# A change to a kernel

A Trainium2 kernel in raw Bass. Each change is traced through the code before it is run; then its result is given, and at the end why.

## The inputs

The reference program's inputs, by name, type and shape:

~~~text
x: float32 [1250, 512]
src: int32 [20000]
dst: int32 [20000]
L0_gnn_Wq: float32 [2, 512, 512]
L0_gnn_bq: float32 [2, 512]
L0_gnn_Wk: float32 [2, 512, 512]
L0_gnn_Wv: float32 [2, 512, 512]
L0_gnn_Wo: float32 [2, 512, 512]
L0_gnn_bo: float32 [2, 512]
L0_gnn_W1: float32 [2, 256, 512]
L0_gnn_b1: float32 [2, 256]
L0_gnn_W2: float32 [2, 512, 256]
L0_gnn_b2: float32 [2, 512]
L0_gnn_g1: float32 [2, 512]
L0_gnn_beta1: float32 [2, 512]
L0_gnn_g2: float32 [2, 512]
L0_gnn_beta2: float32 [2, 512]
L0_gnn_ln_g: float32 [512]
L0_gnn_ln_b: float32 [512]
L0_ffn_and_w1: float32 [160, 160]
L0_ffn_and_b1: float32 [160]
L0_ffn_and_w2: float32 [160, 160]
L0_ffn_and_b2: float32 [160]
L0_ffn_or_w1: float32 [160, 160]
L0_ffn_or_b1: float32 [160]
L0_ffn_or_w2: float32 [160, 160]
L0_ffn_or_b2: float32 [160]
L0_ffn_xor_w1: float32 [160, 160]
L0_ffn_xor_b1: float32 [160]
L0_ffn_xor_w2: float32 [160, 160]
L0_ffn_xor_b2: float32 [160]
~~~

## The kernel

This version passes the check below. Parts that the changes do not touch are left out, as marked.

~~~python
import concourse.bass as bass
from concourse import mybir
from concourse.alu_op_type import AluOpType as ALU
from contextlib import ExitStack
import numpy as np
F32 = mybir.dt.float32
F32R = mybir.dt.float32r
BF16 = mybir.dt.bfloat16
F16 = mybir.dt.float16
I32 = mybir.dt.int32
ACT = mybir.ActivationFunctionType
AX = mybir.AxisListType
ds = bass.ds
N, D, H, F, LAYERS, E = 1250, 512, 8, 256, 2, 20000
# ... lines 15 to 17 left out
NT = 125
TILES = N // NT
DC = D // P
# ... lines 21 to 26 left out
GROUP = 2
GN = GROUP * NT
GROUPS = TILES // GROUP
# ... lines 30 to 34 left out
OPS = ("and", "or", "xor")
ROUND = 2.0 ** 23
PARTS_X = (slice(0, 6), slice(6, TILES))
LOADS_X = tuple(slice(i, i + 2) for i in range(0, TILES, 2))
SPREAD = (slice(0, 120), slice(120, NT))
def gnn_ffn(nc, x, src, dst, gnn, ffn, out):
    ctx = ExitStack()
    with ctx:
        def sem(name):
            return ctx.enter_context(nc.semaphore(name))
# ... lines 45 to 76 left out
        bias_d = nc.dram_tensor("edge_bias", [N, N], F32, kind="Internal").ap()
        v_d = nc.dram_tensor("values", [N, D], F32, kind="Internal").ap()
# ... lines 79 to 138 left out
        wk_in = sem("wk_in")
        x_in = [sem(f"x_in{k}") for k in range(len(LOADS_X))]
        e_in, consts, e_float, e_turned, hits_ready, hits_turned = (sem(s) for s in (
            "e_in", "consts", "e_float", "e_turned", "hits_ready", "hits_turned"))
        reach_ready, span_turned, table_ready, ln_moment, ln_asked, ln_root, ln_scale = (sem(s) for s in (
            "reach_ready", "span_turned", "table_ready", "ln_moment", "ln_asked", "ln_root", "ln_scale"))
        h_ready, h_turned, h_hi_ready, h_kept, h_reduced, h_split = (sem(s) for s in (
            "h_ready", "h_turned", "h_hi_ready", "h_kept", "h_reduced", "h_split"))
        minus_ready = sem("minus_ready")
        onehots_ready, onehot_used, counts_ready = (sem(s) for s in ("onehots_ready", "onehot_used", "counts_ready"))
        more_ready, log_ready, bias_ready, res_stored, step0 = (sem(s) for s in (
            "more_ready", "log_ready", "bias_ready", "res_stored", "step0"))
        bias_stored = [sem("bias_stored0"), sem("bias_stored1")]
        shift_in, x_shifted = (sem(s) for s in ("shift_in", "x_shifted"))
        shifted_stored = [sem("shifted_stored0"), sem("shifted_stored1")]
        turn = {k: sem("turn_" + k) for k in ("pe", "dve", "act", "pool", "sp")}
# ... lines 155 to 157 left out
        def shift(ops, tiles):
            rows = xs[:, tiles, :]
            every = shift_all[:, :].rearrange("p (a d) -> p a d", a=1).to_broadcast([NT, tiles.stop - tiles.start, D])
            return ops.tensor_tensor(rows, rows, every, ALU.add)
        def spans_of(engine, j, n=1):
            _, values = nc.values_load_multi_w_load_instructions(
                table[0:1, ds(j, n), :].rearrange("p j a -> p (j a)"), engines=[engine.engine], min_val=0, max_val=TILES * EDGE_TILES)
            return [(nc.s_assert_within(values[3 * i], 0, EDGE_TILES - 1),
                     nc.s_assert_within(values[3 * i + 1], 2, EDGE_TILES // RING + 1),
                     values[3 * i + 2]) for i in range(n)]
        WT_AT = (("RL", 16384), ("RL", 0), ("RP", 0))
        wt_hi = [place(f"wt_hi{r}", [P, DC, D], F32R, region, at_) for r, (region, at_) in enumerate(WT_AT)]
        wt_lo = [place(f"wt_lo{r}", [P, DC, D], F32R, region, at_ + 8192) for r, (region, at_) in enumerate(WT_AT)]
        k_lo = [place(f"k_lo{i}", [P, N], F32R, "RL", 32768 + 5024 * i) for i in range(2)]
        w_nat = [dict(wq=place("wq_nat0", [P, DC, D], F32, "R8"), wv=place("wv_nat0", [P, DC, D], F32, "R8"),
                      wk=place("wk_nat0", [P, DC, D], F32, "R8")),
                 dict(wq=place("wq_nat1", [P, DC, D], F32, "R8"), wv=place("wv_nat1", [P, DC, D], F32, "RP", 10240),
                      wk=place("wk_nat1", [P, DC, D], F32, "RV", 2048))]
        k_stack = place("k_stack", [P, H * N], F32R, "R2")
        q_t = place("q_t", [P, DC, N], F32, "R3")
        v_stage = place("v_stage", [NT, TILES, D], F32, "RA")
        scores_bias = place("scores_bias", [NT, TILES, N], F32, "RL")
        probs = place("probs", [NT, 4, N], F32, "RP")
        probs_t = place("probs_t", [NT, 2, 2, TILES, GN], F32, "R1")
        v_pair = place("v_pair", [NT, 2, TILES, 2 * DH], F32, "RV")
        q_split = place("q_split", [P, 2, GN], F32R, "R8")
        q_stack = place("q_stack", [P, 2, 2, 2, GN], F32R, "R8", 2016)
        attn = place("attn", [P, DC, N], F32, "RA")
        a_hi = place("a_hi", [P, DC, N], F32R, "R1")
        a_lo = place("a_lo", [P, DC, N], F32R, "R1", 20000)
        wo_hi, wo_lo = (place(f"wo_{s}", [P, DC, D], F32R, "RL", 8192 * i) for i, s in enumerate(("hi", "lo")))
        w1_hi, w1_lo = (place(f"w1_{s}", [P, DC, F], F32R, "RL", 16384 + 4096 * i) for i, s in enumerate(("hi", "lo")))
        w2_hi, w2_lo = (place(f"w2_{s}", [P, FC, D], F32R, "RL", 24576 + 4096 * i) for i, s in enumerate(("hi", "lo")))
        wo_nat = place("wo_nat", [P, DC, D], F32, "R2")
        w1_nat = place("w1_nat", [P, FC, D], F32, "R2", 8192)
        w2_nat = place("w2_nat", [P, DC, F], F32, "R2", 12288)
        resid = place("resid", [P, DC, N], F32, "R3")
        t1 = place("t1", [P, DC, N], F32, "RP")
        h1_hi = place("h1_hi", [P, DC, N], F32R, "R2")
        h1_lo = place("h1_lo", [P, DC, N], F32R, "R2", 20000)
        r_full = place("r_full", [P, FC, N], F32, "R8")
        r_hi = place("r_hi", [P, FC, N], F32R, "R3")
        r_lo = place("r_lo", [P, FC, N], F32R, "R3", 10016)
        proj = {k: sem("p_" + k) for k in ("wq", "wv", "vec", "bias_q", "filled", "hi", "done", "copied")}
        k_stored = [sem("k_stored0"), sem("k_stored1")]
        v_stored = sem("v_stored")
        bias_in = [sem(f"bias_in{g}") for g in range(GROUPS)]
        v_in = [sem("v_in0"), sem("v_in1")]
        q_in = [sem("q_in0"), sem("q_in1")]
        att = {k: sem("a_" + k) for k in ("q_hi", "q_split", "s_ready", "s_free", "peak", "neg_peak", "exp", "mass", "inv", "probs",
                                          "t_ready", "t_free0", "t_free1", "o_ready", "o_free")}
        oph = {k: sem("o_" + k) for k in ("wo", "w1", "w2", "res", "filled", "hi", "done", "a_hi", "a_lo", "asked", "root",
                                          "t_done", "h1_hi", "h1_lo", "h1_lo_last", "r_hi", "r_lo0", "r_lo1", "h_hi", "h_lo", "h_lo_last", "g_done", "step")}
        def clear(engine, sems):
            for s in sems:
                engine.sem_clear(s)
        def weight(w, c):
            return w.rearrange("l (c p) i -> p (l c) i", p=P)
        def products(kind, chunks):
            return [(kind, c, n) for c in chunks for n in range(3)]
        def turns(kind):
            return [(kind, i) for i in range(DC)]
        V_JOBS, Q_JOBS, K_JOBS = [("v", i) for i in range(TILES)], products("q", range(DC)), products("k", range(DC))
        Q_FIRST = [("q", c, n) for n in range(3) for c in range(DC)]
        JOBS = (turns("wq") + Q_FIRST[:10] + turns("wv") + Q_FIRST[10:] + V_JOBS + turns("wk") + K_JOBS,
                K_JOBS[0:8] + turns("wv") + K_JOBS[8:] + V_JOBS[0:6] + turns("wq") + V_JOBS[6:] + Q_JOBS)
        RING_OF = (dict(wq=0, wv=1, wk=2), dict(wk=1, wv=0, wq=2))
        BANKS = ((3, 3, 6, 7, 3, 4, 5, 3, 6, 7, 3, 6) + tuple((4, 5, 7, 3, 6)[i % 5] for i in range(len(JOBS[0]) - 11)),
                 tuple((t + 2) % 8 for t in range(len(JOBS[1]) + 1)))
        K_WAVE = 8
        SPLIT = ("wk", "wq", "wv", "k")
        GAP_TURNS = {0: (0, 1), 1: (2,), 2: (3,), 3: (4,)}
        GAP_REDUCES = {1: (0, 1), 2: (2,), 3: (3,), 4: (4,)}
        GAP_ENDS = (1, 4, 7, 11, 18, 22, 25, 28, 34, len(JOBS[0]))
        LOWER_FIRST = {2: 1, 5: 2, 6: 2, 8: 3, 12: 4}
        TURN_AFTER = {3: (2, 3), 4: (5, 6)}
        def gap_jobs(j):
            return range(GAP_ENDS[j - 1] if j else 0, GAP_ENDS[j])
        def split_count(layer, t):
# ... lines 237 to 276 left out
        def projected(act, layer, t):
            job, bank = JOBS[layer][t], pb[:, bank_of(layer, t), :]
            act.wait_ge(proj["filled"], t + 1)
            if job[0] == "k":
                c, (s0, sn) = job[1], CHUNKS[job[2]]
                for half in range(2):
                    own, s = slice(half * DH, half * DH + DH), (2 * c + half) * N + s0
# ... lines 284 to 291 left out
            elif job[0] == "v":
# ... lines 293 to 298 left out
                nc.scalar.activation(v_stage[:, job[1], :], bank[0:NT, :], ACT.Copy).then_inc(proj["copied"], 1)
            else:
                nc.scalar.activation(wt_hi[RING_OF[layer][job[0]]][:, job[1], :], bank, ACT.Copy).then_inc(proj["hi"], 1)
        def reduced(dve, layer, t):
            job, bank = JOBS[layer][t], pb[:, bank_of(layer, t), :]
            dve.wait_ge(proj["hi"], split_count(layer, t + 1))
            if job[0] == "k":
                c, (s0, sn) = job[1], CHUNKS[job[2]]
                if not job[2] and c >= 2:
                    dve.wait_ge(k_stored[c % 2], 32 * (c // 2))
                if not job[2] and layer == 0 and c < 2:
                    for k in range(2):
                        dve.wait_ge(bias_stored[k], 32 * (TILES // 2))
                for half in range(2):
                    own, s = slice(half * DH, half * DH + DH), (2 * c + half) * N + s0
                    op = nc.vector.tensor_tensor(k_lo[c % 2][own, s0:s0 + sn], bank[own, 0:sn], f32(k_stack[own, s:s + sn]), ALU.subtract)
            else:
                r = RING_OF[layer][job[0]]
                op = nc.vector.tensor_tensor(wt_lo[r][:, job[1], :], bank, f32(wt_hi[r][:, job[1], :]), ALU.subtract)
            op.then_inc(proj["done"], 1)
        def scaled_bias(dve):
            dve.wait_ge(proj["vec"], 128)
            nc.vector.tensor_scalar(bq_scaled[:, :], vec[:, BQ:BQ + DC], float(DH) ** -0.5, None, ALU.mult).then_inc(proj["bias_q"], 1)
        def vectors(sp, layer):
            for name, col, n in (("bq", BQ, DC), ("bo", BO, DC), ("b2", B2, DC), ("g1", G1, DC), ("beta1", BE1, DC),
                                 ("g2", G2, DC), ("beta2", BE2, DC), ("b1", B1, FC)):
                with nc.allow_non_contiguous_dma("one column per 128 features"):
                    sp.dma_start(vec[:, col:col + n],
                                 gnn[name].rearrange("l (c p) -> p (l c)", p=P)[:, layer * n:(layer + 1) * n]).then_inc(proj["vec"], 16)
        def k_stacked(sp, layer, c):
            sp.wait_ge(proj["done"], split_count(layer, JOBS[layer].index(("k", c, 2)) + 1))
            for half in range(2):
# ... lines 331 to 349 stand in the diff
        UNITS = 4 * PASSES
        PARTS = ((0, 4), (4, 4), (8, 2))
        T_LAG, PV_LAG = 3, 7
        PV_BATCHES = {0: range(0, TILES), 2: range(TILES, 2 * TILES)}
        SLOTS = 4 * (PASSES - 1) + PV_LAG + max(PV_BATCHES) + 1
        part_engine = (0, 1, 0)
        def unit(u):
            n, k = divmod(u, 4)
            return n, k % 2, k // 2
        def freed(e, parts):
            return sum(part_engine[t % 3] == e for t in range(parts))
        def q_in_at(n):
            return 64 * (n // 2 + 1) + 1
        def bring(e, u, copy, parts):
            for i, (j0, jn) in enumerate(PARTS):
                if part_engine[i] == e and (j0, jn) in parts:
                    n, half, tile = unit(u)
                    copy(3 * u + i, probs_t[:, n % 2, half, j0:j0 + jn, tile * NT:(tile + 1) * NT],
                         pb[0:NT, 5 + (3 * u + i) % 2, 0:jn * NT].rearrange("p (j n) -> p j n", j=jn))
        def split(pool, n):
            c, g = divmod(n, GROUPS)
            if n >= 1:
                pool.wait_ge(q_in[(n - 1) % 2], q_in_at(n - 1))
            qv = q_t[:, c, g * GN:(g + 1) * GN]
            nc.gpsimd.tensor_copy(q_split[:, 0, :], qv).then_inc(att["q_hi"], 1)
            pool.wait_ge(att["q_hi"], n + 1)
            nc.gpsimd.tensor_tensor(q_split[:, 1, :], qv, f32(q_split[:, 0, :]), ALU.subtract).then_inc(att["q_split"], 1)
        def stacked(sp, n):
            sp.wait_ge(att["q_split"], n + 1)
            if n >= 2:
                sp.wait_ge(att["s_free"], 5 + 12 * (n - 1))
            for half in range(2):
                own = slice(half * DH, half * DH + DH)
                for to in (slice(0, DH), slice(DH, 2 * DH)):
                    sp.dma_start(f32(q_stack[to, n % 2, half, :, :]), f32(q_split[own, :, :])).then_inc(q_in[n % 2], 16)
        ROWS = 2 * TILES
        NF = len(ROWS_GE) + 1
# ... lines 387 to 396 left out
        OWN = slice(4, 9)
# ... lines 398 to 435 left out
        fin = {k: sem("f_" + k) for k in ("x0", "x1", "gain", "cleared", "w", "w_split", "w_all", "consts", "factors", "t2_act", "t2_dve",
# ... lines 437 to 439 left out
        def part(k):
            return slice(SPANS[k][0], SPANS[k][-1] + 1)
        def rows_of(k):
            return slice(2 * SPANS[k][0], 2 * (SPANS[k][-1] + 1))
        with nc.Block(no_gpsimd_drain=True) as block:
            @block.sync
            def _(sp):
# ... lines 447 to 449 left out
                for k, tiles in enumerate(LOADS_X):
                    for rows in SPREAD:
                        sp.dma_start(xs[rows, tiles, :], xv[rows, tiles, :]).then_inc(x_in[k], 16)
# ... lines 453 to 455 left out
                bv = bias_d.rearrange("(t p) s -> p t s", p=NT)
                def bias_out(j):
                    sp.wait_ge(bias_ready, j + 1)
                    for rows in SPREAD:
                        sp.dma_start(bv[rows, j:j + 1, :], bias_row[rows, j % 2:j % 2 + 1, :]).then_inc(bias_stored[j % 2], 16)
                def shifted(k):
                    sp.wait_ge(x_shifted, 2 - k)
                    for rows in SPREAD:
                        sp.dma_start(shifted_d.rearrange("(t p) d -> p t d", p=NT)[rows, PARTS_X[k], :],
                                     xs[rows, PARTS_X[k], :]).then_inc(shifted_stored[k], 16)
                def residual(j0, j1):
                    sp.wait_ge(h_kept, j1)
                    cols = slice(j0 * NT, j1 * NT)
                    for c in range(0, DC, 2):
                        sp.dma_start(res_d[:, c:c + 2, cols], t2[:, c:c + 2, cols]).then_inc(res_stored, 16)
                def turned_out(name):
                    sp.wait_ge(proj["filled"], JOBS[0].index((name, DC - 1)) + 1)
                bias_out(0)
                turned_out("wq")
                sp.dma_start(w_nat[0]["wv"][:, :, :], weight(gnn["Wv"], DC)[:, 0:DC, :]).then_inc(proj["wv"], 16)
                bias_out(1)
                bias_out(2)
                residual(0, 8)
                bias_out(3)
                residual(8, TILES)
                shifted(1)
                bias_out(4)
                shifted(0)
                turned_out("wv")
                sp.dma_start(w_nat[0]["wk"][:, :, :], weight(gnn["Wk"], DC)[:, 0:DC, :]).then_inc(wk_in, 16)
                for j in range(5, TILES - 1):
                    bias_out(j)
                for s in q_in:
                    sp.sem_inc(s, 1)
                sp.wait_ge(proj["copied"], len(V_JOBS) + len(Q_JOBS))
# ... lines 491 to 501 stand in the diff
                nc.gpsimd.memset(eye[:, :], 0.0).then_inc(turn["pool"], 1)
                pool.wait_ge(turn["pool"], 1)
                nc.gpsimd.affine_select(out=eye[:, :], in_=eye[:, :], compare_op=ALU.not_equal, fill=1.0,
                                        base=0, pattern=[[-1, P]], channel_multiplier=1).then_inc(turn["pool"], 1)
                pool.wait_ge(turn["pool"], 2)
                nc.gpsimd.tensor_copy(ident_r[:, :], eye[:, :]).then_inc(consts, 1)
                nc.gpsimd.tensor_scalar(minus_ident[:, :], eye[:, :], -1.0, 1.0, ALU.mult, ALU.mult).then_inc(minus_ready, 1)
                nc.gpsimd.iota(tile_lo[:, :], [[NT, TILES]], base=0, channel_multiplier=0,
                               allow_small_or_imprecise_dtypes=True).then_inc(consts, 1)
                nc.gpsimd.iota(tile_hi[:, :], [[NT, TILES]], base=NT, channel_multiplier=0,
                               allow_small_or_imprecise_dtypes=True).then_inc(consts, 1)
                nc.gpsimd.iota(from_front[:, :], [[1, 2]], base=1, channel_multiplier=2,
                               allow_small_or_imprecise_dtypes=True).then_inc(consts, 1)
                nc.gpsimd.iota(from_back[:, :], [[-1, 2]], base=EDGE_TILES, channel_multiplier=-2,
                               allow_small_or_imprecise_dtypes=True).then_inc(consts, 1)
                nc.gpsimd.memset(e_col[:, :, :], -1.0).then_inc(consts, 1)
                nc.gpsimd.iota(iota[:, :], [[1, N]], base=0, channel_multiplier=0,
                               allow_small_or_imprecise_dtypes=True).then_inc(consts, 1)
                nc.gpsimd.memset(minus_one[:, :], -1.0).then_inc(consts, 1)
                nc.gpsimd.memset(one_row[:, :], 1.0).then_inc(consts, 1)
                nc.gpsimd.memset(zero_row[:, :], 0.0).then_inc(consts, 1)
                nc.gpsimd.memset(log_bias[:, :], 1.0).then_inc(consts, 1)
                nc.gpsimd.memset(peak[:, :, :], FLOOR).then_inc(consts, 1)
                pool.wait_ge(proj["copied"], len(V_JOBS) + len(Q_JOBS))
                pool.wait_ge(proj["filled"], JOBS[0].index(("wk", DC - 1)) + 1)
                for n in range(2):
                    split(pool, n)
            @block.scalar
            def _(act):
                def turned(jj, b):
# ... lines 532 to 752 left out
        def final_out(sp):
            ov = out.rearrange("(t p) d -> p t d", p=NT)
            for t0, t1_ in Y_GROUPS:
# ... lines 756 to 759 left out
                for rows in SPREAD:
                    for cols in (slice(0, 80), slice(112, D)):
                        sp.dma_start(ov[rows, t0:t1_, cols], y_out[rows, t0:t1_, cols]).then_inc(fin["stored"], 16)
            sp.wait_ge(fin["out"], 1)
            for rows in SPREAD:
                sp.dma_start(ov[rows, :, 80:112], y_out[rows, :, 80:112]).then_inc(fin["stored"], 16)
# ... lines 766 to 811 left out
        def final_scalar(act):
# ... lines 813 to 816 left out
            for tiles in MOMENTS_ACT:
# ... lines 818 to 821 left out
                own = slice(tiles[0], tiles[-1] + 1)
# ... lines 823 to 828 left out
            root(0, 1, slice(0, TILES))
# ... lines 830 to 912 left out
        def final_vector(dve):
# ... lines 914 to 944 left out
            inverse(0, 1, slice(0, TILES))
# ... lines 946 to 975 left out
            def inputs(k):
                tiles, rows = part(k), rows_of(k)
                n = rows.stop - rows.start
                quads = slice(4 * tiles.start, 4 * tiles.stop)
# ... lines 980 to 988 left out
                link(nc.vector.tensor_copy(f_hi[:, rows, :], f_raw[:, rows, :]))
                link(nc.vector.tensor_tensor(f_lo[:, rows, :], f_raw[:, rows, :], f32(f_hi[:, rows, :]), ALU.subtract))
                dve.wait_ge(fin["chosen"], k + 1)
                picks = chosen[:, rows, :, :].rearrange("p r k (o a) -> p r (k o) a", a=1).to_broadcast([NT, n, 6, NF])
                for half, f in enumerate((f32(f_hi[:, rows, :]), f_lo[:, rows, :])):
                    to = feats[:, rows, half * FK // 2:(half + 1) * FK // 2].rearrange("p r (o f) -> p r o f", f=NF)
# ... lines 995 to 1002 left out
                dve.wait_ge(fin["w_sel"], i + 1)
                if i >= 2:
                    dve.wait_ge(fin["sum"], 2 * i - 2)
                for r in range(2):
                    nc.vector.scalar_tensor_tensor(weighted[:, (2 * i + r) % FOUR, :], pb[0:NT, 2 + i % HID_BANKS, 2 * HALF * r:2 * HALF * r + UNIT],
                                                   0.0, w_sel[:, i, :], ALU.max, ALU.mult, accum_out=ysum[:, i, r:r + 1]).then_inc(fin["sum"], 1)
            dve.wait_ge(fin["sum"], 2 * TILES)
            link(nc.vector.tensor_scalar(sel[:, :, :], ysum[:, :, :], 0.0, ROUND, ALU.max, ALU.add))
            link(nc.vector.tensor_scalar(sel[:, :, :], sel[:, :, :], ROUND + 15.0, ROUND, ALU.min, ALU.subtract))
            dve.wait_ge(fin["masks"], 2)
            link(nc.vector.tensor_tensor(hot[:, :, :, :], sel[:, :, :].rearrange("p t (r a) -> p t r a", a=1).to_broadcast([NT, TILES, 2, 16]),
                                         nodes_steps[:, :, :].rearrange("p t (a b) -> p t a b", a=1).to_broadcast([NT, TILES, 2, 16]), ALU.is_equal))
            hv = hot[:, :, :, :].rearrange("p t r b -> p t (r b)")
            dve.wait_ge(fin["y_act"], Y_POOL[0])
            dve.wait_ge(fin["y_pool"], len(Y_POOL))
            nc.vector.scalar_tensor_tensor(y_out[:, :, 80:112], hv, 2.0, y_out[:, :, 80:112], ALU.mult, ALU.add).then_inc(fin["out"], 1)
        for layer in range(LAYERS):
            last_layer = layer == LAYERS - 1
            with nc.Block(no_gpsimd_drain=True) as block:
                @block.sync
                def _(sp):
                    if layer:
                        clear(sp, oph.values())
                    vv = v_d.rearrange("(t p) d -> p t d", p=NT)
                    def values(c):
                        sp.wait_ge(att["o_free"], 1 + GROUPS * (c - 1))
                        for rows in SPREAD:
                            sp.dma_start(v_pair[rows, c % 2, :, :], vv[rows, :, c * 2 * DH:(c + 1) * 2 * DH]).then_inc(v_in[c % 2], 16)
                    def bias_part(j0, j1):
                        for rows in SPREAD:
                            sp.dma_start(scores_bias[rows, j0:j1, :], bv[rows, j0:j1, :]).then_inc(bias_in[j0 // GROUP], 16)
# ... lines 1034 to 1049 stand in the diff
                            values(c + 1)
                    sp.dma_start(resid[:, :, :], res_d).then_inc(oph["res"], 16)
                    sp.wait_ge(att["s_free"], 5 + 3 * UNITS)
                    sp.dma_start(wo_nat[:, :, :], weight(gnn["Wo"], DC)[:, ds(layer * DC, DC), :]).then_inc(oph["wo"], 16)
                    sp.dma_start(w1_nat[:, :, :], weight(gnn["W1"], FC)[:, ds(layer * FC, FC), :]).then_inc(oph["w1"], 16)
                    sp.dma_start(w2_nat[:, :, :], weight(gnn["W2"], DC)[:, ds(layer * DC, DC), :]).then_inc(oph["w2"], 16)
                    sp.wait_ge(att["o_free"], 1 + PASSES)
                @block.gpsimd
                def _(pool):
                    def normalised(u):
                        pool.wait_ge(att["inv"], u + 1)
                        nc.gpsimd.tensor_scalar(probs[:, u % 4, :], probs[:, u % 4, :], mass_inv[:, u % 4:u % 4 + 1], 1.0,
                                                ALU.mult, ALU.mult).then_inc(att["probs"], 1)
                    for u in range(UNITS):
                        if u % 4 == 2 and u // 4 + 2 < PASSES:
                            split(pool, u // 4 + 2)
                        normalised(u)
                @block.tensor
                def _(pe):
                    def scores(slot, i):
                        n, half, tile = unit(slot)
                        if slot % 4 == 0 and i == 0:
                            pe.wait_ge(q_in[n % 2], q_in_at(n))
                            pe.wait_ge(k_stored[n // GROUPS % 2], 32 * (n // GROUPS // 2 + 1))
                        head = 2 * (n // GROUPS) + half
                        (s0, sn), t = CHUNKS[i], 3 * slot + i
                        pe.wait_ge(att["s_free"], t + 1)
                        for part in range(2):
                            mm = nc.tensor.matmul(pb[0:NT, t % 5, 0:sn],
                                                  q_stack[:, n % 2, half, part, tile * NT:(tile + 1) * NT],
                                                  k_stack[:, head * N + s0:head * N + s0 + sn], start=part == 0, stop=part == 1)
                        mm.then_inc(att["s_ready"], 1)
                    def turned(u, i):
                        if i == 0:
                            pe.wait_ge(att["probs"], u + 1)
                        (j0, jn), t = PARTS[i], 3 * u + i
                        if t >= 2:
                            e = part_engine[(t - 2) % 3]
                            pe.wait_ge(att[f"t_free{e}"], freed(e, t - 1))
# ... lines 1089 to 1091 left out
                        mm.then_inc(att["t_ready"], 1)
                    def values(n, steps):
                        c = n // GROUPS
                        if steps[0] == 0:
                            for e in range(2):
                                pe.wait_ge(att[f"t_free{e}"], freed(e, 12 * (n + 1)))
                            pe.wait_ge(att["o_free"], n + 1)
                            if c >= 2:
                                pe.wait_ge(v_in[c % 2], 32 * (c // 2))
                        for k in steps:
                            j, half = divmod(k, 2)
                            mm = nc.tensor.matmul(pb[half * DH:(half + 1) * DH, 7, 0:GN],
                                                  v_pair[:, c % 2, j, half * DH:(half + 1) * DH],
                                                  probs_t[:, n % 2, half, j, :], start=j == 0, stop=j == TILES - 1)
                        if steps[-1] == 2 * TILES - 1:
                            mm.then_inc(att["o_ready"], 1)
                    for slot in range(SLOTS):
                        u = slot - T_LAG
                        n, piece = divmod(slot - PV_LAG, 4)
                        if slot == T_LAG:
                            pe.wait_ge(att["o_free"], 1)
                            keep_clock(7, 14)
                        for i in range(3):
                            if slot < UNITS:
                                scores(slot, i)
                            if 0 <= u < UNITS:
                                turned(u, i)
                        if slot >= PV_LAG and piece in PV_BATCHES:
                            values(n, PV_BATCHES[piece])
                @block.scalar
                def _(act):
                    act.sem_inc(att["o_free"], 1)
                    def copy(t, to, of):
                        act.wait_ge(att["t_ready"], t + 1)
                        nc.scalar.activation(to, of, ACT.Copy).then_inc(att["t_free0"], 1)
# ... lines 1127 to 1132 stand in the diff
                    def exponent(u):
                        act.wait_ge(att["neg_peak"], u + 1)
                        nc.scalar.activation(probs[:, u % 4, :], probs[:, u % 4, :], ACT.Exp, bias=neg_peak[:, u % 4:u % 4 + 1],
                                             accum_out=mass[:, u % 4:u % 4 + 1]).then_inc(att["exp"], 1)
                    for slot in range(SLOTS + 1):
                        n, piece = divmod(slot - PV_LAG - max(PV_BATCHES) - 1, 4)
                        if n >= 0 and piece == 0:
                            out_of(n)
                        u = slot - T_LAG
                        if 0 <= u < UNITS:
                            bring(0, u, copy, PARTS[:1])
                        if 0 <= slot - 1 < UNITS:
                            exponent(slot - 1)
                        if 0 <= u < UNITS:
                            bring(0, u, copy, PARTS[2:])
                @block.vector
                def _(dve):
                    dve.sem_inc(att["s_free"], 5)
                    def copy(t, to, of):
                        dve.wait_ge(att["t_ready"], t + 1)
                        nc.vector.tensor_copy(to, of).then_inc(att["t_free1"], 1)
                    def scored(slot, i):
                        n, half, tile = unit(slot)
                        if slot % 4 == 0 and i == 0 and n < GROUPS:
                            dve.wait_ge(bias_in[n], 64 if n == 1 else 32)
                        (s0, sn), t = CHUNKS[i], 3 * slot + i
                        dve.wait_ge(att["s_ready"], t + 1)
                        nc.vector.tensor_tensor_reduce(
                            out=probs[:, slot % 4, s0:s0 + sn], in0=pb[0:NT, t % 5, 0:sn],
                            in1=scores_bias[:, (n % GROUPS) * GROUP + tile, s0:s0 + sn], scale=1.0, scalar=-3e38,
                            op0=ALU.add, op1=ALU.max, accum_out=peak[:, slot % 4, i:i + 1]).then_inc(att["s_free"], 1)
                    def inverted(u):
                        dve.wait_ge(att["exp"], u + 1)
                        nc.vector.tensor_scalar(mass[:, u % 4:u % 4 + 1], mass[:, u % 4:u % 4 + 1], 1e-16, None, ALU.add).then_inc(att["mass"], 1)
                        dve.wait_ge(att["mass"], u + 1)
                        nc.vector.reciprocal(mass_inv[:, u % 4:u % 4 + 1], mass[:, u % 4:u % 4 + 1]).then_inc(att["inv"], 1)
                    for slot in range(UNITS + T_LAG):
# ... lines 1170 to 1176 left out
                        if slot < UNITS:
                            scored(slot, 1)
                            scored(slot, 2)
                            dve.wait_ge(att["s_free"], 5 + 3 * slot + 3)
                            nc.vector.tensor_reduce(neg_peak[:, slot % 4:slot % 4 + 1], peak[:, slot % 4, :], AX.X, ALU.max,
                                                    negate=True).then_inc(att["neg_peak"], 1)
            waves = ([[("wo", i)] for i in range(DC)] + [products("o", (0, 1))]
                     + [[("w1", i)] for i in range(2)] + [[("w2", i)] for i in range(2)]
                     + [[job] for job in products("o", (2, 3))]
                     + [[("f", c, n) for n in range(3) for c in range(FC)]] + ([] if last_layer else [[("wk", i)] for i in range(DC)])
                     + [[job] for job in products("g", range(DC))])
            ojobs = [job for wave in waves for job in wave]
            g_first = ojobs.index(("g", 0, 0))
            turned_at = [t for t, job in enumerate(ojobs) if job[0] in ("wo", "w1", "w2", "wk")]
            first_turned = turned_at[:DC + 4]
            def weight_part(kind, i):
                if kind == "wk":
                    r = RING_OF[1]["wk"]
                    return wt_hi[r][:, i, :], wt_lo[r][:, i, :]
                if kind == "w1":
                    return tuple(w[:, 2 * i:2 * i + 2, :].rearrange("p a b -> p (a b)") for w in (w1_hi, w1_lo))
                return tuple(w[:, i, :] for w in ((wo_hi, wo_lo) if kind == "wo" else (w2_hi, w2_lo)))
            def pieces(c):
                return (slice(0, N),) if c < DC - 1 else (slice(0, N // 2), slice(N // 2, N))
            def low(engine, ops, c, y, hi, lo, hi_sem, lo_sem):
                for i, cols in enumerate(pieces(c)):
                    engine.wait_ge(oph[hi_sem], c + i + 1)
                    ops.tensor_tensor(lo[:, c, cols], y[:, c, cols], f32(hi[:, c, cols]), ALU.subtract).then_inc(oph[lo_sem], 1)
            def rectified_low(ops, c, n):
                s0, sn = CHUNKS[n]
                ops.tensor_tensor(r_lo[:, c, s0:s0 + sn], r_full[:, c, s0:s0 + sn], f32(r_hi[:, c, s0:s0 + sn]),
                                  ALU.subtract).then_inc(oph[f"r_lo{c}"], 1)
            with nc.Block(no_gpsimd_drain=True) as block:
                @block.sync
                def _(sp):
                    clear(sp, [*att.values(), *bias_in, *v_in, *q_in, v_stored, *k_stored])
                    one = lambda v: v.rearrange("(a n) -> a n", a=1)
                    if last_layer:
                        sp.dma_start(gain_all[:, :], one(gnn["ln_g"]).to_broadcast([NT, D])).then_inc(fin["gain"], 16)
                        sp.wait_ge(fin["cleared"], 1)
                        for o, name in enumerate(OPS):
                            w1, b1 = ffn[name + "_w1"], ffn[name + "_b1"]
                            sp.dma_start(w_in[0:2, o, 0:GE], w1[0:2, :]).then_inc(fin["w"], 16)
                            sp.dma_start(w_in[2:5, o, 0:GE], w1[44:47, :]).then_inc(fin["w"], 16)
                            sp.dma_start(w_in[5:6, o, 0:GE], one(b1)).then_inc(fin["w"], 16)
                            with nc.allow_non_contiguous_dma("one column of w2"):
                                sp.dma_start(w_in[5:6, o, HALF:HALF + GE],
                                             ffn[name + "_w2"][:, RESULT:RESULT + 1].rearrange("n a -> a n")).then_inc(fin["w"], 16)
                            sp.dma_start(w_in[5:6, o, HALF + GE:HALF + UNIT], one(ffn[name + "_b2"])[:, RESULT:RESULT + 1]).then_inc(fin["w"], 16)
                        sp.wait_ge(oph["filled"], max(t for t, job in enumerate(ojobs) if job[0] == "o") + 1)
                        for k in range(2):
                            for rows in SPREAD:
                                sp.dma_start(x_in2[rows, part(k), :], shifted_d.rearrange("(t p) d -> p t d", p=NT)[rows, part(k), :]).then_inc(fin[f"x{k}"], 16)
                        sp.wait_ge(fin["w_split"], 2)
                        for k, weights in enumerate((w_in_hi, w_in_lo, w_in_hi, w_in_lo)):
                            for o in range(len(OPS)):
                                rows = slice((k * len(OPS) + o) * NF, (k * len(OPS) + o + 1) * NF)
                                sp.dma_start(f32(w_all[rows, :]), f32(weights[:, o, :])).then_inc(fin["w_all"], 16)
                        final_out(sp)
                    else:
                        sp.dma_start(w_nat[layer + 1]["wk"][:, :, :], weight(gnn["Wk"], DC)[:, ds((layer + 1) * DC, DC), :]).then_inc(wk_in, 16)
                        sp.wait_ge(oph["h1_lo"], DC - 1)
                        sp.wait_ge(oph["h1_lo_last"], 2)
                        sp.dma_start(w_nat[1]["wv"][:, :, :], weight(gnn["Wv"], DC)[:, DC:2 * DC, :]).then_inc(proj["wv"], 16)
                        for i in range(FC):
                            sp.wait_ge(oph[f"r_lo{i}"], 3)
                        sp.dma_start(w_nat[1]["wq"][:, :, :], weight(gnn["Wq"], DC)[:, DC:2 * DC, :]).then_inc(proj["wq"], 16)
                        for c in range(DC):
                            sp.wait_ge(oph["t_done"], DC + 1 + c + len(pieces(c)))
                            sp.dma_start(res_d[:, c, :], t2[:, c, :]).then_inc(res_stored, 16)
                        sp.wait_ge(oph["g_done"], 3 * DC)
                        vectors(sp, 1)
                        for s in q_in:
                            sp.sem_inc(s, 1)
                        for c in range(DC):
                            k_stacked(sp, 1, c)
# ... lines 1253 to 1262 stand in the diff
                    if last_layer:
                        nc.gpsimd.memset(w_in[:, :, :], 0.0)
                        nc.gpsimd.iota(order_in[:, :], [[0, len(OPS)]], base=0, channel_multiplier=1,
                                       allow_small_or_imprecise_dtypes=True).then_inc(fin["consts"], 1)
                        pool.wait_ge(fin["consts"], 1)
                        nc.gpsimd.tensor_scalar(w_in[:, :, GE:UNIT].rearrange("p o a -> p (o a)"), order_in[:, :], NF - 1.5, None, ALU.is_gt).then_inc(fin["cleared"], 1)
                    for c in range(DC - 1):
                        low(pool, nc.gpsimd, c, t1, h1_hi, h1_lo, "h1_hi", "h1_lo")
                    for n in range(3):
                        pool.wait_ge(oph["done"], ojobs.index(("f", 1, n)) + 1)
                        rectified_low(nc.gpsimd, 1, n)
                    if last_layer:
                        pool.wait_ge(fin["cleared"], 1)
                        pool.wait_ge(fin["w"], 16 * 5 * len(OPS))
                        nc.gpsimd.tensor_copy(w_in_hi[:, :, :], w_in[:, :, :]).then_inc(fin["w_split"], 1)
                        pool.wait_ge(fin["w_split"], 1)
                        nc.gpsimd.tensor_tensor(w_in_lo[:, :, :], w_in[:, :, :], f32(w_in_hi[:, :, :]), ALU.subtract).then_inc(fin["w_split"], 1)
                        final_gpsimd(pool)
                    else:
                        for c in range(DC - 1):
                            low(pool, nc.gpsimd, c, t2, h_hi, h_lo, "h_hi", "h_lo")
                        pool.wait_ge(oph["h_lo"], DC - 1)
                        pool.wait_ge(proj["copied"], len(V_JOBS) + 3)
                        for n in range(2):
                            split(pool, n)
                @block.tensor
                def _(pe):
                    for wave in waves:
                        first = ojobs.index(wave[0])
                        kind = wave[0][0]
# ... lines 1293 to 1356 left out
                def _(act):
# ... lines 1358 to 1393 left out
                    for c in range(DC):
# ... lines 1395 to 1400 left out
                        if c and last_layer:
                            scaled(c - 1, slice(0, N))
# ... lines 1403 to 1531 left out
~~~

## The check

Each version is built for the chip and then run in the instruction-level simulator with its race detector on. The run must end, and the outputs must be finite and agree with the reference within bounds. A version can fail by a data race, a semaphore race, a deadlock, NaN or inf, wrong values, a read of memory that it has not written, or a refusal by the build. The simulator fills memory that was never written with NaN and refuses most reads of bytes that still belong to an earlier tile. The race detector takes semaphore waits and drains, with what follows from them, as order. Queue order serves between TensorE's matmuls and transposes, except in the row-tile case below; on another engine it does not order a compute instruction's write after an earlier compute instruction's read, whatever the distance. It also counts as data races, when nothing orders them, two engines on one PSUM bank and 32-partition quadrant, reads included; two matmuls from different row tiles of one tiling mode into one bank and quadrant; and two Pool instructions in which different Q7 cores both read or both write the same 16 partitions, the cores being counted from each operand's start partition. A wait on an engine's compute instruction covers its earlier compute instructions. Most reads of SBUF or PSUM bytes last written under another tensor's name are refused, padding included.

## Change 1, to the kernel above

~~~diff
--- before.py
+++ after.py
@@ -331,19 +331,22 @@
                 own, other = slice(half * DH, half * DH + DH), slice((1 - half) * DH, (1 - half) * DH + DH)
                 cols = slice((2 * c + half) * N, (2 * c + half + 1) * N)
                 sp.dma_start(f32(k_stack[other, cols]), f32(k_lo[c % 2][own, :])).then_inc(k_stored[c % 2], 16)
-        def values_out(sp):
+        V_FIRST = 3
+        def values_out(sp, tiles):
             for rows in SPREAD:
-                sp.dma_start(v_d.rearrange("(t p) d -> p t d", p=NT)[rows, :, :], v_stage[rows, :, :]).then_inc(v_stored, 16)
+                sp.dma_start(v_d.rearrange("(t p) d -> p t d", p=NT)[rows, tiles, :], v_stage[rows, tiles, :]).then_inc(v_stored, 16)
         def first_bias(sp):
             bv = bias_d.rearrange("(t p) s -> p t s", p=NT)
             for rows in SPREAD:
                 sp.dma_start(scores_bias[rows, 0:GROUP, :], bv[rows, 0:GROUP, :]).then_inc(bias_in[0], 16)
             for rows in SPREAD:
                 sp.dma_start(scores_bias[rows, GROUP:GROUP + 1, :], bv[rows, GROUP:GROUP + 1, :]).then_inc(bias_in[1], 16)
-        def next_bias(sp):
+        def second_bias(sp):
             bv = bias_d.rearrange("(t p) s -> p t s", p=NT)
             for rows in SPREAD:
                 sp.dma_start(scores_bias[rows, GROUP + 1:2 * GROUP, :], bv[rows, GROUP + 1:2 * GROUP, :]).then_inc(bias_in[1], 16)
+        def third_bias(sp):
+            bv = bias_d.rearrange("(t p) s -> p t s", p=NT)
             for rows in SPREAD:
                 sp.dma_start(scores_bias[rows, 2 * GROUP:3 * GROUP, :], bv[rows, 2 * GROUP:3 * GROUP, :]).then_inc(bias_in[2], 16)
         PASSES = PAIRS * GROUPS
@@ -491,11 +494,13 @@
                 sp.wait_ge(bias_stored[0], 32 * (TILES // 2))
                 sp.wait_ge(bias_stored[1], 32 * (TILES // 2 - 1))
                 first_bias(sp)
-                next_bias(sp)
                 bias_out(TILES - 1)
-                for n in range(2):
-                    stacked(sp, n)
-                for c in range(DC - 1):
+                stacked(sp, 0)
+                k_stacked(sp, 0, 0)
+                second_bias(sp)
+                k_stacked(sp, 0, 1)
+                stacked(sp, 1)
+                for c in range(2, DC - 1):
                     k_stacked(sp, 0, c)
             @block.gpsimd
             def _(pool):
@@ -1034,16 +1039,20 @@
                     bv = bias_d.rearrange("(t p) s -> p t s", p=NT)
                     if layer == 0:
                         k_stacked(sp, 0, DC - 1)
-                        values_out(sp)
+                        third_bias(sp)
+                        values_out(sp, slice(0, V_FIRST))
+                    stacked(sp, 2)
                     for k in range(2):
                         sp.wait_ge(k_stored[k], 32 * (DC // 2))
                     bias_part(3 * GROUP, 4 * GROUP)
-                    stacked(sp, 2)
+                    stacked(sp, 3)
                     bias_part(4 * GROUP, 5 * GROUP)
-                    stacked(sp, 3)
                     clear(sp, [*proj.values(), wk_in, res_stored])
-                    sp.wait_ge(v_stored, 32)
-                    for n in range(4, PASSES):
+                    stacked(sp, 4)
+                    if layer == 0:
+                        values_out(sp, slice(V_FIRST, TILES))
+                    sp.wait_ge(v_stored, 64)
+                    for n in range(5, PASSES):
                         stacked(sp, n)
                         c, g = divmod(n, GROUPS)
                         if c >= 1 and c + 1 < PAIRS and g == GROUPS - 2:
@@ -1127,6 +1136,8 @@
                     def out_of(n):
                         if n == 0:
                             act.wait_ge(v_stored, 32)
+                        if n == GROUPS:
+                            act.wait_ge(v_stored, 64)
                         act.wait_ge(att["o_ready"], n + 1)
                         c, g = divmod(n, GROUPS)
                         nc.scalar.activation(attn[:, c, g * GN:(g + 1) * GN], pb[:, 7, 0:GN], ACT.Copy).then_inc(att["o_free"], 1)
@@ -1253,10 +1264,12 @@
                         sp.wait_ge(proj["copied"], 1)
                         first_bias(sp)
                         sp.wait_ge(proj["copied"], len(V_JOBS))
-                        next_bias(sp)
+                        second_bias(sp)
+                        third_bias(sp)
                         for n in range(2):
                             stacked(sp, n)
-                        values_out(sp)
+                        values_out(sp, slice(0, V_FIRST))
+                        values_out(sp, slice(V_FIRST, TILES))
                         sp.wait_ge(proj["vec"], 128)
                 @block.gpsimd
                 def _(pool):
~~~

### Trace

1. The diff, hunk by hunk.
- `values_out` takes `tiles`: `v_stage` (RA), `v_d`, `v_stored`, 32 per call. `V_FIRST = 3`.
- `next_bias` is divided into `second_bias` (tile 3, `bias_in[1]`) and `third_bias` (tiles 4 and 5, `bias_in[2]`).
- Layer 0 projection tail on SP: `stacked(0)`, `k_stacked(0)`, `second_bias`, `k_stacked(1)`, `stacked(1)`, `k_stacked(2)`.
- Attention on SP: `third_bias`, values tiles 0 to 2, `stacked(2)` before the `k_stored` waits, `stacked(3)` and `stacked(4)` moved, values tiles 3 to 9 in layer 0 only, wait `v_stored` 64, loop from 5.
- `out_of`: a wait for 64 at `n == GROUPS`.
- Between layers: both bias pieces, two stackings, then both `values_out` calls back to back.

2. Tail of layer 0: is there a cycle? `stacked(0)` waits `q_split` 1. Pool gives it in `split(0)`. `split(1)` waits `q_in[0]` at 64*1+1 = 65, which is the initial 1 plus four DMAs of `stacked(0)`, already issued. `k_stacked(0)` waits `proj["done"]`; the reduction for c = 0 waits `bias_stored` 160 on both semaphores, and `bias_out(9)` is issued before. The reduction for c = 2 waits `k_stored[0]` 32, from `k_stacked(0)`, also issued. `stacked(1)` needs `split(1)`, which is free by then. No cycle.

3. Bias memory in RL. A tile is 1250*4 = 5000 bytes. `second_bias` writes 15000 to 20000, over `wt_hi[0]` from 16384. SP has waited `proj["copied"]` for all V and Q jobs. `third_bias` writes 20000 to 30000, below `k_lo` at 32768. `bias_part(6, 8)` writes 30000 to 40000 and still follows both `k_stored` waits of 64. DVE waits `bias_in[1]` at 64 = 32 + 32 and `bias_in[2]` at 32. The counts hold.

4. Attention on SP: can the new order starve? `stacked(2)` waits `s_free` 5+12 = 17, units 0 to 3; these need bias group 0 and `k_stored[0]` 32, both supplied. `stacked(3)` waits 29, units 0 to 7, with groups 0 and 1. `stacked(4)` waits 41, units 0 to 11, with group 2 from `third_bias`. Pass 3 uses group 3, issued before `stacked(3)`. Group 4 is issued before `stacked(4)`. Nothing waits on a DMA placed behind its own wait.

5. Does PE's `k_stored[0]` wait for 32 mix increments of c = 0 and c = 2? The c = 2 DMAs follow `proj["done"]`, whose reduction waited `k_stored[0]` 32. The c = 0 pair has reached its full count before c = 2 is issued, so 32 has one meaning.

6. RA overlap. `v_stage` tiles occupy 2048 bytes each, so tiles 0 to 2 cover 0 to 6144. `attn` chunk c = 0 covers 0 to 5000 and is written by `out_of(0..4)`. Chunk 1 starts at 5000 at n = 5 = `GROUPS`, where ACT waits 64. The byte ranges match the division, provided 32 means the first two DMAs and 64 all four.

7. Layer 0: can the second `values_out` be in flight when ACT waits 32? It follows `stacked(4)`, thus `s_free` 41, thus `scored(11, 2)`. That waits for scores of slot 11 on PE. PE at slot 10 issued `turned(7, 2)`, t = 23, which waits `t_free0` to cover t-2 = 21, the ACT copy of unit 7 part 0. ACT performs that copy at slot 10, after `out_of(0)`, whose slot is 7+2+1 = 10. So ACT's wait for 32 has passed before the second pair is issued. Only the first two DMAs can meet it. Closed for layer 0. SP's 64 is the total, and `values(2)` at n = 8 reads `v_d` after it.

8. Layer 1: the same question. SP starts the operations block of layer 0 with `clear(... v_stored ...)`. Later it runs `values_out(sp, slice(0, V_FIRST))` and at once `values_out(sp, slice(V_FIRST, TILES))`. Four DMAs, 16 each, go out with no wait on `v_stored` between them. The next SP line is `sp.wait_ge(proj["vec"], 128)`, which concerns other DMAs.

9. In the attention of layer 1 the `if layer == 0` branches are skipped. SP reaches `sp.wait_ge(v_stored, 64)` only after `stacked(4)`, whose `s_free` 41 by step 7 lies after ACT's `out_of(0)`. ACT executes `act.wait_ge(v_stored, 32)` at `n == 0` with all four DMAs possibly outstanding. PE's own wait, `v_in` for c >= 2, comes later. Does a printed wait make ACT inherit 64? `o_ready` comes from PE, `bias_in` and `q_in` concern other transfers. None does.

10. Does issue order on SP's queue save it? The Trainium skill, page "DMA: Bandwidth & Descriptors", states that completion is not FIFO per issuing engine and that two DMAs in flight sharing one semaphore can pass an intermediate count before the first has landed. Here 32 can be formed by increments of the pair for tiles 3 to 9, or by parts of all four, while a DMA still reads tiles 0 to 2. The row groups differ too: 120 rows against 5. Engine drains at a block's end are not shown to wait for these DMAs; the kernel keeps an explicit `v_stored` wait in the next block.

11. Consequence. ACT then writes `attn[:, 0, 0:250]`, bytes 0 to 1000, the range the first pair reads from `v_stage` tile 0. The intended order rests on the ambiguous 32. Earlier the two DMAs totalled 32, so that wait was complete.

12. Remaining: `clear(proj ...)` follows the `k_stored` waits and `stacked(3)`; delaying `stacked(4)` adds no use of `proj`. New operands are ordinary SP slices of SBUF and DRAM, with no new space.

13. Weighing: layer 0 holds through the slot chain. The layer 1 wait of 32 can be met by any of four unordered DMAs' increments, on every schedule where order must be proven. The ambiguous wait is met before the dependent write. The forecast is a semaphore race on `v_stored`, with a data race on RA second.

Verdict before the run: it fails with a semaphore race (chance of passing: 14 in 100).

### Result

The version failed with a semaphore race.

~~~text
SemaphoreRace: Activation (I-13685) waits for semaphore $155 v_stored >= 32, which can be met by SP (I-9277) (incremented it to 16), SP (I-9278) (incremented it to 32) and also by SP (I-9279) (incremented it to 48), SP (I-9280) (incremented it to 64): on hardware the wait may pass after either.
~~~

## Trying a fix

Steps 8 to 10 find it: I-9277 to I-9280 are layer 1's back-to-back `values_out` DMAs, and Activation's I-13685 is `out_of(0)`'s wait for 32. A repair must order the second pair after the first pair's increments, so SP waits between the calls.

~~~diff
--- before.py
+++ after.py
@@ -1270,4 +1270,5 @@
                             stacked(sp, n)
                         values_out(sp, slice(0, V_FIRST))
+                        sp.wait_ge(v_stored, 32)
                         values_out(sp, slice(V_FIRST, TILES))
                         sp.wait_ge(proj["vec"], 128)
~~~

After the clear, only two DMAs can supply SP's 32, so the later pair follows the increments that Activation's 32 counts. The total stays 64, and SP's new wait depends only on DMAs already issued, so it adds no cycle. Layer 0 is ordered by its slot chain, as step 7 holds. The remaining risk is a fault in the reordered attention that this message hid; the byte ranges and `q_in` counts recounted here speak against it. Chance of passing: 88 in 100.

The patched version passed the check.

The run confirms that ordering layer 1's second pair after the first pair's 32 cures the fault; the patched version was not run on a chip. Layer 1 gives up the overlap of the two pairs, while the division and layer 0's late second pair stay. No other place needs mending. The try's "must" is too strict: ordering the second pair after Activation's wait, as layer 0 does, would also be safe. Its "recounted here" is false: the try prints no recount. Steps 3 and 6 give the byte ranges, and of the `q_in` counts step 2 derives only 65.

## Why change 1 failed

An increment that a wait did not count, but that could help meet it in place of a counted one, is safe only if ordered after the wait or after the increments counted. Before the change 32 was the full total; after it, layer 1's second pair is ordered after neither. On a chip, by the Trainium skill's rule for k, 120 rows use 15 engines and 5 rows 5, so immediate parts 1, 11, 1 and 11 give 24 before data lands (not run). Layer 1's remaining Q jobs and first slots make an overwrite unlikely (not run).

The trace in hindsight. The forecast was right. Steps 8 to 10 decided it.

Step 7 recounts correctly: t = 23 waits for `freed(0, 22)` = 15, which includes t = 21, copied by ACT after `out_of(0)` in slot 10; so layer 0 issues its second pair after ACT's wait, and needed no edit. Step 6 also holds: 6144 bytes of tiles 0 to 2 cover chunk 0's 5000. Step 12 wrongly calls `stacked(sp, 4)` delayed: it followed the `clear` before the change too, and the diff only brings it ahead of the `v_stored` wait. Its conclusion on `proj` stands.

The doubt over bias and stacking order in steps 2 to 4 is settled for the simulator, because the patched version keeps those lines. The second fault named, the data race on RA, is not reported there: the first pair reaches its full 32 before the second is issued.

To carry over. When one transfer is divided into parts that still share a semaphore, check every call site for a wait for the first part's count while the second part may be in flight; an order that holds in one layer may be missing where the calls stand back to back.
